# A change to a kernel

A Trainium2 kernel in raw Bass. Each change is traced through the code before it is run; then its result is given, and at the end why.

## The inputs

From the reference program:

~~~python
kernel_name = 'mk_vit_tower_d1_tok_img1024_r4_061dac'
~~~

The reference program's inputs, by name, type and shape:

~~~text
x: float32 [32, 3, 96, 96]
L0_tok_W: float32 [256, 768]
L0_tok_b: float32 [256]
L0_tok_cls_token: float32 [1, 1, 256]
L0_tok_pos_enc: float32 [1, 37, 256]
L0_attn_Wq: float32 [256, 256]
L0_attn_Wk: float32 [256, 256]
L0_attn_Wo: float32 [256, 256]
L0_attn_U_b: float32 [256, 64]
L0_attn_V_b: float32 [256, 64]
L0_attn_W_b: float32 [256, 64]
L0_attn_bias_b: float32 [256]
L0_attn_U_t: float32 [256, 64]
L0_attn_V_t: float32 [256, 64]
L0_attn_W_t: float32 [256, 64]
L0_attn_X_t: float32 [256, 64]
L0_attn_bias_t: float32 [256]
L0_attn_alpha: float32 []
L0_ffn_w_router: float32 [256, 8]
L0_ffn_b_router: float32 [8]
L0_ffn_w1: float32 [8, 256, 1024]
L0_ffn_b1: float32 [8, 1024]
L0_ffn_w2: float32 [8, 1024, 256]
L0_ffn_b2: float32 [8, 256]
~~~

## The kernel

This version passes the check below. Parts that the changes do not touch are left out, as marked.

~~~python
import concourse.bass as bass
from concourse import mybir
from contextlib import ExitStack
import numpy as np
B, CH, IMG, PATCH = 32, 3, 96, 16
NP_ = IMG // PATCH
T = NP_ * NP_ + 1
N = B * T
D = 256
KD = D // 128
R = 64
NE, F = 8, 1024
KF = F // 128
CAP = max(1, int(1.25 * N / NE))
SLOT_TILES = 2
PAIRS = KF // 2
SL = CAP + CAP % 2
ST = 96
SIZES = [min(ST, SL - s * ST) for s in range(SLOT_TILES)]
TT = 128
NT = -(-N // TT)
LAST = N - (NT - 1) * TT
KP = CH * PATCH * PATCH // 128
GROUPS = [(0, 3), (3, 3), (6, 2), (8, 2)]
HEADS = [(0, 3), (3, 3), (6, 4)]
HELD = 1
PICKS = [range(1), range(1, 6), range(6, NT)]
BRIDGES = {('slots', 2): 2}
WARM_UP = 6
CHOICES = [(0, 3), (3, 3), (6, 4)]
ENDS = [0] + [-(-(t0 + n) * TT // T) for t0, n in HEADS[:2]] + [B]
PATCHES = list(zip(ENDS[:-1], ENDS[1:]))
NP2 = T - 1
FIRST = PATCHES[0][1] * NP2
PIECES = [(0, 1), (1, 3), (3, KP)]
SPLIT = (1, 2)
INSIDE = KP // 2 - 1
WIDTHS = [min(N, (t0 + n) * TT) - t0 * TT for t0, n in HEADS]
WIDE = max(PATCHES[g][1] - PATCHES[g][0] for g in SPLIT) * NP2
EPS = 1e-5
VECS = T + 4
READ = NE + 1
HALF = D // 2
ROW = D + READ
STRIDES = {3: ROW, 2: 512}
FLOOR = -87.5
SC = NE * SLOT_TILES
PARTS = 3
ID_SUM = 2
ID_PARTS = ID_SUM + 1
EVEN_ROWS = 16
NOWHERE = 1000.0
def layout(*widths):
    ends = np.cumsum(widths)
    return [slice(int(e - w), int(e)) for w, e in zip(widths, ends)]
C_WR1, C_ID, C_WR0, C_SCALE, C_NEG, C_IOTA, C_IDS, C_TRASH, C_EPS = layout(
    READ, 128, READ, T, TT, SL + 1, ID_SUM * NT, SC, 1)
A_WQ, A_WK, A_WO, A_V, A_W, A_U, A_X = layout(KD * D, KD * D, KD * D, KD * 2 * R, KD * 2 * R,
                                              KD * (2 * R + 1), KD * 2 * R)
V_VEC, V_B1, V_B2, V_WR, V_ALPHA, V_BR = layout(KD * VECS, NE * KF, NE * KD, KD * NE, 1, NE)
def constants():
# ... lines 62 to 73 left out
    return c
def even_runs(rows):
    whole = rows // EVEN_ROWS * EVEN_ROWS
    return [(0, whole), (whole, rows)] if whole < rows else [(0, rows)]
def blocks(a):
    return a.reshape(-1, 128, a.shape[-1]).transpose(1, 0, 2).reshape(128, -1)
def vit_block(nc, first, patches, const, vectors, attn, w1, w2, b2_rows, xrows, out):
    f32r = mybir.dt.float32r
    f32, bf16, i32, u32 = mybir.dt.float32, mybir.dt.bfloat16, mybir.dt.int32, mybir.dt.uint32
    ALU, ACT, AX = mybir.AluOpType, mybir.ActivationFunctionType, mybir.AxisListType
    with ExitStack() as ctx:
        def sb(name, shape, dt=f32):
            return ctx.enter_context(nc.sbuf_tensor(name, shape, dt))
        def sem(name):
            return ctx.enter_context(nc.semaphore(name))
# ... lines 89 to 95 left out
        def wide(ap, k=KD):
            return ap.rearrange("p (k n) -> p k n", k=k)
        def grid(row, tiles, k, n, p=TT):
            return row.rearrange("p (a b n) -> p a b n", a=1, b=1).broadcast_to((p, tiles, k, n))
        def spread(per_choice, tiles, n, p=TT):
            return per_choice.rearrange("p t (k a) -> p t k a", a=1).broadcast_to((p, tiles, 2, n))
# ... lines 102 to 122 left out
        prod = sb("prod", [128, N])
        xn = sb("xn", [TT, NT, D])
        h2 = sb("h2", [TT, NT, D + 2 * READ])
        onehot = sb("onehot", [TT, NT, SL])
        rows_in = [sb(f"rows_in{q}", [ST, SLOT_TILES, D]) for q in range(2)]
        def held(i, k):
            return first_t[:, :, :].rearrange("p k d -> p (k d)")[:, i * SL:(i + k) * SL].rearrange("p (k s) -> p k s", k=k)
# ... lines 130 to 132 left out
        def in_parts(n):
            return [wide(flat_parts[:, i * KD * WIDTHS[n]:(i + 1) * KD * WIDTHS[n]]) for i in range(2)]
# ... lines 135 to 145 left out
        m_h, m_l = (sb(n, [128, 3, KD, 2 * R], f32r) for n in ("m_h", "m_l"))
        uw = sb("uw", [128, ROW])
        u_scale = sb("u_scale", [128, 1])
        bias_o = sb("bias_o", [128, KD])
# ... lines 150 to 167 left out
        which = sb("which", [TT, NT, 8], u32)
# ... lines 169 to 196 left out
        ps = ctx.enter_context(nc.psum_tensor("ps", [128, 8 * 512], f32))
        def bank(b):
            return ps[:, b * 512:(b + 1) * 512]
        UP_BANKS = (0, 1, 2, 3)
        IN_BANK = 5
        MARKS_BANK = 6
        DOWN_BANKS = (4, 7)
# ... lines 204 to 214 left out
        psum_filled = sem("psum_filled")
        dve_drained = sem("dve_drained")
        act_drained = sem("act_drained")
        dve_step = sem("dve_step")
        var_ready, std_ready = sem("var_ready"), sem("std_ready")
        squared = sem("squared")
        stats1_ready, stats2_ready = sem("stats1_ready"), sem("stats2_ready")
        rows_stored = [sem(f"rows_stored{g}") for g in range(len(GROUPS))]
        out_stored = sem("out_stored")
        added = sem("added")
# ... lines 225 to 229 left out
        w2_in = [sem(f"w2_in{q}") for q in range(2)]
        first_w1_in, first_w2_in = sem("first_w1_in"), sem("first_w2_in")
        onehot_ready, picked = sem("onehot_ready"), sem("picked")
        slots_placed, slots_found = sem("slots_placed"), sem("slots_found")
        places_known, rows_marked = sem("places_known"), sem("rows_marked")
        marks_ready, marks_looked, src_ready, dst_ready = (
            sem(n) for n in ("marks_ready", "marks_looked", "src_ready", "dst_ready"))
        gathered = [sem(f"gathered{q}") for q in range(2)]
        in_turned, buf_ready, half_ready = sem("in_turned"), sem("buf_ready"), sem("half_ready")
        up_done, hid_ready, down_done, out_t_ready = (
            sem(n) for n in ("up_done", "hid_ready", "down_done", "out_t_ready"))
        out_turned, out_s_ready = sem("out_turned"), sem("out_s_ready")
        logits_read, biases_ready = sem("logits_read"), sem("biases_ready")
        slots_known = sem("slots_known")
        w2_high, w2_split = sem("w2_high"), sem("w2_split")
        hid_high, hid_split, low_read = sem("hid_high"), sem("hid_split"), sem("low_read")
        prepared = sem("prepared")
        last_b2_in = sem("last_b2_in")
        A, B_, C, E = range(len(GROUPS))
        UNITS = [("proj", A, 0), ("mac", 0, 2), ("uw", 0, 1), ("norm1", A, 0), ("proj", B_, 3), ("uw2", 0, 1),
                 ("norm1", B_, 3), ("xn_t", A, 1), ("proj", C, 2), ("a", A, 0), ("norm1", C, 1), ("xn_t", B_, 3),
                 ("zc", A, 2), ("zc", B_, 3), ("xn_t", C, 1), ("a", B_, 2), ("z", C, 0), ("zc", C, 0), ("norm2", A, 3),
                 ("a", C, 1), ("norm2", B_, 2), ("norm2", C, 3), ("slots", 0, 0), ("norm2", E, 1), ("pick", 0, 2), ("slots", 1, 0),
                 ("pick", 1, 2), ("slots", 2, 1), ("pick", 2, 2)]
        PLACE = {(kind, n): u for u, (kind, n) in enumerate(unit[:2] for unit in UNITS if unit[0] != "pick")}
        PICK_SLOT = 2
        HALVES_BEFORE = {("z", C): A}
        DVE_ORDER = [("proj", A), ("uw", 0), ("proj", B_), ("stats1", B_), ("xn_low", A), ("rstd1", B_), ("proj", C),
                     ("stats1", C), ("xn_low", B_), ("rstd1", C), ("sums", A), ("sums", B_), ("xn_low", C), ("prod", A),
                     ("prod", B_), ("sums", C), ("prod", C), ("rstd2", A), ("choose", 0), ("place", 0), ("count", 0),
                     ("rstd2", B_), ("choose", 1), ("rstd2", C),
                     ("place", 1), ("rstd2", E), ("choose", 2), ("below", 0), ("place", 2), ("count", 1), ("count", 2)]
        ACT_ORDER = [("mac", 0), ("root1", A), ("norm1", A), ("uw2", 0), ("m_high", 0), ("xn_high", A), ("root1", B_),
                     ("norm1", B_), ("xn_high", B_), ("root1", C), ("norm1", C), ("xn_high", C), ("keep2", A),
                     ("squares2", A), ("root2", A), ("keep2", B_),
                     ("squares2", B_), ("root2", B_), ("keep2", C), ("squares2", C), ("root2", C), ("keep2", E),
                     ("squares2", E), ("root2", E), ("rows2", C), ("rows2", E), ("exp", 0)]
        POOL_ROWS = (A, B_)
        POOL_TILES = 3
        STORE_ORDER = [("keep2", A), ("keep2", B_), ("rows2", A), ("keep2", C), ("rows2", B_), ("keep2", E), ("rows2", C),
                       ("rows2", E)]
        EARLY = [("stats1", A), ("rstd1", A)]
        LAST_READ = {"proj": "proj", "uw": "uw", "uw2": "uw2", "z": "sums", "zc": "sums", "xn_t": "xn_low", "a": "prod", "slots": "count",
                     "norm2": "keep2", "mac": "mac", "norm1": "norm1"}
        def last_read(kind, n):
            return LAST_READ[kind], n
        READS = [last_read(kind, n) for kind, n, _ in UNITS if kind != "pick"]
        READS += [step for step in ACT_ORDER if step[0] == "rows2"]
        DVE_READS = [step for step in DVE_ORDER if step in READS]
        ACT_READS = [step for step in ACT_ORDER if step in READS]
        def drained(eng, kind, n):
            done(eng, last_read(kind, n))
        def done(eng, step):
            if step[0] == "rows2" and step[1] in POOL_ROWS:
                eng.wait_ge(rows_made, POOL_ROWS.index(step[1]) + 1)
            elif step in DVE_READS:
                eng.wait_ge(dve_drained, DVE_READS.index(step) + 1)
            else:
                eng.wait_ge(act_drained, ACT_READS.index(step) + 1)
        def nth(order, kinds, step):
            return [s for s in (EARLY if order is DVE_ORDER else []) + order if s[0] in kinds].index(step) + 1
        def slot(kind, n):
            s = next(unit[2] for unit in UNITS if unit[:2] == (kind, n))
            return ps[:, s * 1024:(s + 1) * 1024]
        def slots_at(n):
            at = n % 2 * 512
            return slot("slots", n)[0:TT, at:at + CHOICES[n][1] * NE]
        pick_slot = wide(ps[:, PICK_SLOT * 1024:(PICK_SLOT + 1) * 1024])[:, :, 0:SL]
        def filled(eng, kind, n):
            eng.wait_ge(psum_filled, PLACE[kind, n] + 1)
            return slots_at(n) if kind == "slots" else slot(kind, n)
        def rows_of(t):
            return TT if t < NT - 1 else LAST
        def patch_cols(g):
            a, b = PATCHES[g]
            return KP * (a * NP2 - FIRST), KP * (b * NP2 - FIRST)
        def row_start(n, i):
            return i * STRIDES[GROUPS[n][1]]
        def tile_parts(a, b):
            return [(TT, a, b)] if b < NT else [(TT, a, NT - 1), (LAST, NT - 1, NT)]
        def head_of(g):
            return min(g, C)
        def head_cols(h):
            t0, n = HEADS[h]
            return t0 * TT, min(N, (t0 + n) * TT)
        def patch_width(g):
            return (PATCHES[g][1] - PATCHES[g][0]) * NP2
        def raw_patches(g):
            return wide(patch_t[:, slice(*patch_cols(g))], KP)
        def halves(row):
            return row.rearrange("p (h d) -> p h d", h=2)
        def both_halves(row):
            return row[:, 0:2 * (HALF + READ)].rearrange("p (h d) -> p h d", h=2)[:, :, 0:HALF]
        def normal_rows(eng, g):
            t0, n = GROUPS[g]
            for t in range(t0, t0 + n):
                r = rows_of(t)
                dst, src = halves(xn[0:r, t]), both_halves(h2[0:r, t])
                mul, add = rstd[0:r, NT + t:NT + t + 1], nmr[0:r, NT + t:NT + t + 1]
                if g in POOL_ROWS:
                    ins = eng.tensor_scalar(dst, src, mul, add, ALU.mult, ALU.add)
                else:
                    ins = eng.activation(dst, src, ACT.Identity, bias=add, scale=mul)
            return ins
        block = ctx.enter_context(nc.Block())
        @block.sync
        def _(sp):
# ... lines 337 to 346 left out
            def load_w1(e, into, landed):
                sp.dma_start(into, w1[e].rearrange("(k p) f -> p k f", p=128)).then_inc(landed, 16)
            def load_w2(e, into, landed):
                sp.dma_start(into, w2[e].rearrange("(k p) d -> p k d", p=128)).then_inc(landed, 16)
# ... lines 351 to 356 left out
            for s, size in enumerate(SIZES):
                sp.dma_start(out[N + s * ST:N + s * ST + size], zeros[0:size, :]).then_inc(out_stored, 16)
            def store_rows(dram, rows, t0, n, stored):
                whole = n - (t0 + n == NT)
                for a, b in even_runs(TT):
                    sp.dma_start(dram[t0 * TT:(t0 + whole) * TT].rearrange("(t p) d -> p t d", p=TT)[a:b],
                                 rows[a:b, t0:t0 + whole]).then_inc(stored, 16)
                if whole < n:
                    for a, b in even_runs(LAST):
                        sp.dma_start(dram[N - LAST + a:N - LAST + b], rows[a:b, NT - 1]).then_inc(stored, 16)
            drained(sp, "uw", 0)
            drained(sp, "mac", 0)
# ... lines 369 to 372 left out
            for step in STORE_ORDER:
                if step[0] == "rows2":
                    done(sp, step)
                    store_rows(xrows, xn, *GROUPS[step[1]], rows_stored[step[1]])
                elif step[0] == "keep2":
                    done(sp, step)
                    for h in range(2):
                        at = h * (HALF + READ)
                        store_rows(out[:, h * HALF:(h + 1) * HALF], h2[:, :, at:at + HALF], *GROUPS[step[1]], out_stored)
            def load_behind(e, q):
                sp.wait_ge(up_done, (e - 1) * PAIRS)
                load_w1(e, w1_s[q], w1_in[q])
                sp.wait_ge(down_done, (e - 1) * KD)
                load_w2(e, w2_s[q], w2_in[q])
# ... lines 387 to 395 left out
        def _(pool):
# ... lines 397 to 401 left out
            def by_image(ap):
                return ap.rearrange("p (b t) -> p b t", t=T)
            images = by_image(same_image[:, :])
            pool.memset(images[:, :, 0:1], 0.0).then_inc(pool_set, 1)
            pool.memset(images[:, :, 1:T], 1.0).then_inc(pool_set, 1)
            pool.memset(h2[:, NT - 1, HALF:HALF + READ], 0.0).then_inc(pool_set, 1)
            pool.memset(squares[:, NT - 1:NT], 0.0).then_inc(pool_set, 1)
            pool.memset(xn[:, NT - 1], 0.0).then_inc(pool_set, 1)
            pool.memset(at_p[:, NT - 1], 0.0).then_inc(pool_set, 1)
            pool.wait_ge(const_in, 16)
            pool.tensor_copy(by_image(z_s[:, :]), scale.rearrange("p (b t) -> p b t", b=1).broadcast_to((128, B, T))
                             ).then_inc(pool_step, 1)
            def add_bias(n):
                c0, c1 = head_cols(n)
                drained(pool, "proj", n)
                for k in range(KD):
                    ins = pool.tensor_scalar(hb_t[:, k, c0:c1], h_t[:, k, c0:c1], bias_o[:, k:k + 1], None, ALU.add)
                ins.then_inc(biased, 1)
# ... lines 420 to 426 left out
            pool.wait_ge(m_split, 3)
            add_bias(B_)
            add_bias(C)
            pool.wait_ge(biased, len(HEADS))
            for n in range(len(HEADS)):
                c0, c1 = head_cols(n)
                pool.wait_ge(z_summed, nth(DVE_ORDER, ("sums",), ("sums", n)))
                pool.tensor_tensor(z_s[R:, c0:c1], z_run[R:, c0:c1], z_s[R:, c0:c1], ALU.mult).then_inc(pool_step, 1)
                pool_steps += 1
# ... lines 436 to 439 left out
            def make_rows(n):
                pool.wait_ge(stats2_ready, nth(DVE_ORDER, ("rstd2",), ("rstd2", n)))
                normal_rows(pool, n).then_inc(rows_made, 1)
            make_rows(A)
            make_rows(B_)
            pool.wait_ge(slots_placed, 1)
            for t in range(POOL_TILES):
# ... lines 447 to 449 left out
            def gather(e, q):
                if e > SLOT_TILES:
                    pool.wait_ge(in_turned, e - 2)
                for s in range(SLOT_TILES):
                    c = e * SLOT_TILES + s
                    pool.indirect_dma_start(
                        out=rows_in[q][0:SIZES[s], s, :], out_offset=None, in_=xrows[:, :],
                        in_offset=bass.IndirectOffsetOnAxis(ap=src_row[0:SIZES[s], c:c + 1], axis=0),
                    ).then_inc(gathered[q], 16)
            def add_out(e, q):
                if e == 0:
                    pool.wait_ge(out_stored, 16 * (len(SIZES) + 2 * (len(GROUPS) * len(even_runs(TT)) + len(even_runs(LAST)))))
                else:
                    pool.wait_ge(added, e * 16 * SLOT_TILES)
                pool.sem_inc(out_free, 1)
                for s in range(SLOT_TILES):
# ... lines 466 to 471 left out
                    ).then_inc(added, 16)
            for g, (t0, n) in enumerate(GROUPS):
                pool.wait_ge(rows_stored[g], 16 * (len(even_runs(TT)) + (t0 + n == NT) * len(even_runs(LAST))))
            pool.memset(spare[:, :], 0.0)
            pool.wait_ge(src_ready, 1)
            gather(1, 1)
            gather(2, 0)
            pool.wait_ge(dst_ready, 1)
            for e in range(1, NE):
                add_out(e - 1, (e - 1) % 2)
                if e + 2 < NE:
                    gather(e + 2, e % 2)
            add_out(NE - 1, (NE - 1) % 2)
        @block.scalar
        def _(act):
            def copy(dst, src):
                return act.activation(dst, src, ACT.Copy)
            def take_roots(kind, g):
                base = 0 if kind == "root1" else NT
                if kind == "root1":
                    act.wait_ge(var_ready, nth(DVE_ORDER, ("stats1",), ("stats1", g)))
                    for r, a, b in tile_parts(HEADS[g][0], sum(HEADS[g])):
                        ins = act.activation(std[0:r, a:b], mv[0:r, a:b, 1], ACT.Sqrt, bias=eps_col[0:r])
                else:
                    act.wait_ge(squared, nth(ACT_ORDER, ("squares2",), ("squares2", g)))
                    a, b = GROUPS[g][0], sum(GROUPS[g])
                    ins = act.activation(std[:, base + a:base + b], squares[:, a:b], ACT.Sqrt, bias=eps_col, scale=1.0 / D)
                ins.then_inc(std_ready, 1)
            def keep2(n):
                t0, c = GROUPS[n]
                p = filled(act, "norm2", n)
                for r, a, b in tile_parts(t0, t0 + c):
                    at = row_start(n, a - t0)
                    if b - a == 1:
                        ins = copy(h2[0:r, a, 0:ROW], p[0:r, at:at + ROW])
                    else:
                        rows = p[0:r, at:at + row_start(n, b - a)].rearrange("p (t d) -> p t d", t=b - a)
                        ins = copy(h2[0:r, a:b, 0:ROW], rows[:, :, 0:ROW])
                ins.then_inc(act_drained, 1)
            def sum_squares(g):
                done(act, ("keep2", g))
                drained(act, "xn_t", head_of(g))
                t0, n = GROUPS[g]
                for t in range(t0, t0 + n):
                    r = rows_of(t)
                    ins = act.activation(halves(xn[0:r, t]), both_halves(h2[0:r, t]), ACT.Square,
                                         bias=h2[0:r, t, HALF + NE:HALF + READ], scale=-1.0,
                                         accum_out=squares[0:r, t:t + 1])
                ins.then_inc(squared, 1)
            def norm1(g):
                p = slot("norm1", g)
                t0, n = HEADS[g]
                for i in range(n):
                    t = t0 + i
                    r = rows_of(t)
                    ins = act.activation(xn[0:r, t], p[0:r, i * D:(i + 1) * D], ACT.Identity,
                                         bias=nmr[0:r, t:t + 1], scale=rstd[0:r, t:t + 1])
                ins.then_inc(act_drained, 1)
            def rows2(g):
                act.wait_ge(stats2_ready, nth(DVE_ORDER, ("rstd2",), ("rstd2", g)))
                normal_rows(act, g).then_inc(act_drained, 1)
            act.wait_ge(pool_set, 2)
            act.activation(idle[:, :], zeros[0:1, 0:1], ACT.Sqrt)
            for i, (a, b) in enumerate(PIECES):
                act.wait_ge(first_in[i], 16)
                copy(tok_h[:, a:b], tok_wt[:, a:b]).then_inc(tok_high, 1)
            def patches_high(g, inside=None):
                act.wait_ge(patch_in[g], 16)
                for k in range(KP):
                    if g != SPLIT[0] and k < KP - 1:
                        act.wait_ge(patch_used, (SPLIT.index(g) - 1) * (KP - 1) + k + 1)
                    elif g != SPLIT[0]:
                        act.wait_ge(psum_filled, PLACE["proj", g - 1] + 1)
                    copy(patch_h[:, k, 0:patch_width(g)], raw_patches(g)[:, k]).then_inc(patch_high, 1)
                    if k == inside:
                        act.wait_ge(const_in, 16)
                        take_roots("root1", A)
            patches_high(SPLIT[0])
            for kind, n in ACT_ORDER:
                if kind == "mac":
                    p = filled(act, kind, n)
                    copy(m_a[:, :, :], p[:, 0:256].rearrange("p (k r) -> p k r", k=KD))
                    copy(m_c[:, :, :], p[:, 256:512].rearrange("p (k r) -> p k r", k=KD)).then_inc(act_drained, 1)
                    patches_high(SPLIT[1], inside=INSIDE + 1)
                elif kind in ("root1", "root2"):
                    if (kind, n) != ("root1", A):
                        take_roots(kind, n)
                elif kind == "m_high":
                    drained(act, "mac", 0)
                    for m, factor in enumerate((m_a, m_c, xt_pad)):
                        copy(m_h[:, m], factor[:, :, :]).then_inc(m_high, 1)
                elif kind == "norm1":
                    if n == C:
                        act.wait_ge(pool_set, 10)
                    act.wait_ge(stats1_ready, nth(DVE_ORDER, ("rstd1",), ("rstd1", n)))
                    norm1(n)
                elif kind == "xn_high":
                    p = filled(act, "xn_t", n).rearrange("p (k s) -> p k s", k=KD)
                    copy(xn_parts[n][0], p[:, :, 0:WIDTHS[n]]).then_inc(xn_high, 1)
                elif kind == "squares2":
                    sum_squares(n)
                elif kind == "keep2":
                    keep2(n)
                elif kind == "rows2":
                    rows2(n)
                elif kind == "uw2":
                    p = filled(act, kind, n)
                    act.wait_ge(dve_step, 1)
                    act.activation(uw[:, :], p[:, 0:ROW], ACT.Copy, scale=u_scale[:, 0:1]).then_inc(act_drained, 1)
                elif kind == "exp":
                    act.wait_ge(below_ready, 1)
                    act.activation(expd[:, :, :], below[:, :, :], ACT.Exp).then_inc(exp_ready, 1)
            act.activation(idle[:, :], eps_col[0:1], ACT.Gelu)
            act.wait_ge(picked, KD)
            copy(buf_t[0][:, 1:], pick_slot[:, 1:]).then_inc(half_ready, 1)
            act.wait_ge(places_known, 1)
            act.activation(row_marks, at_q, ACT.Copy, scale=ids[:, 0:1]).then_inc(rows_marked, 1)
            def hidden(e, q, pair):
                if pair == 0:
                    act.wait_ge(biases_ready, e + 1)
                act.wait_ge(up_done, e * PAIRS + pair + 1)
                for f in (2 * pair, 2 * pair + 1):
                    ins = act.activation(hid[:, f, :], bank(UP_BANKS[pair])[:, (f % 2) * SL:(f % 2 + 1) * SL], ACT.Gelu,
                                         bias=b1_cur[q][:, f:f + 1])
                ins.then_inc(hid_ready, 1)
            def split_w2_high(e, q):
                act.wait_ge(w2_in[q], 8 * (e + q))
                for pair in range(PAIRS):
                    f = slice(2 * pair, 2 * pair + 2)
                    copy(w2_h[q][:, f], w2_s[q][:, f]).then_inc(w2_high, 1)
            def read_low(e):
                for k in range(KD):
                    act.wait_ge(down_done, e * KD + k + 1)
                    copy(out_low[:, k], bank(DOWN_BANKS[k])[:, SL:2 * SL]).then_inc(low_read, 1)
            def weigh(e, q):
                act.wait_ge(out_turned, e + 1)
                act.wait_ge(coef_ready, e + 1)
                act.wait_ge(out_free, e + 1)
                for s, size in enumerate(SIZES):
                    ins = act.activation(out_s[q][0:size, s, :], bank(6)[0:size, s * D:(s + 1) * D], ACT.Copy,
                                         scale=coef_cur[q][0:size, s:s + 1])
                ins.then_inc(out_s_ready, 1)
# ... lines 614 to 630 left out
        def _(dve):
            steps = [0]
            def step(ins):
                steps[0] += 1
                ins.then_inc(dve_step, 1)
                dve.wait_ge(dve_step, steps[0])
            def stats1(g):
                t0, n = HEADS[g]
                p = filled(dve, "norm1", g)
                for i in range(n):
                    r = rows_of(t0 + i)
                    ins = dve.bn_stats(bn[0:r, t0 + i], p[0:r, i * D:(i + 1) * D])
                step(ins)
                for i in range(n):
                    ins = dve.bn_aggr(mv[0:rows_of(t0 + i), t0 + i], bn[0:rows_of(t0 + i), t0 + i])
                ins.then_inc(var_ready, 1)
            def spread_rows(kind, g):
                base = 0 if kind == "rstd1" else NT
                dve.wait_ge(std_ready, nth(ACT_ORDER, ("root1", "root2"), ("root1" if kind == "rstd1" else "root2", g)))
                t0, c = (HEADS if kind == "rstd1" else GROUPS)[g]
                parts = tile_parts(t0, t0 + c) if kind == "rstd1" else [(TT, t0, t0 + c)]
                for r, a, b in parts:
                    ins = dve.reciprocal(rstd[0:r, base + a:base + b], std[0:r, base + a:base + b])
                step(ins)
                if kind == "rstd2":
                    for r, a, b in parts:
                        for t in range(a, b):
                            dve.scalar_tensor_tensor(logit[0:r, t], h2[0:r, t, HALF:HALF + NE], rstd[0:r, NT + t:NT + t + 1],
                                                     b_router_s[0:r], ALU.mult, ALU.add)
                for r, a, b in parts:
                    mean = mv[0:r, a:b, 0] if kind == "rstd1" else h2[0:r, a:b, HALF + NE]
                    ins = dve.scalar_tensor_tensor(nmr[0:r, base + a:base + b], mean, -1.0,
                                                   rstd[0:r, base + a:base + b], ALU.mult, ALU.mult)
                ins.then_inc(stats1_ready if kind == "rstd1" else stats2_ready, 1)
            dve.wait_ge(vec_in, 16)
            dve.wait_ge(pool_set, 7)
# ... lines 667 to 672 left out
            def set_bias():
                dve.wait_ge(attn_in, 16)
                dve.scalar_tensor_tensor(u_cat[:, :, 2 * R], vec_t[:, :, T + 3], alpha_s, vec_t[:, :, T + 2],
                                         ALU.mult, ALU.add).then_inc(bias_ready, 1)
# ... lines 677 to 681 left out
            def patches_low(g, stats_behind=None, rest_behind=None):
                for k in range(KP):
                    dve.wait_ge(patch_high, SPLIT.index(g) * KP + k + 1)
                    w = patch_width(g)
                    dve.tensor_tensor(patch_l[:, k, 0:w], raw_patches(g)[:, k], patch_h[:, k, 0:w], ALU.subtract
                                      ).then_inc(patch_split, 1)
                    if k == stats_behind:
                        stats1(A)
                    if k == rest_behind:
                        spread_rows("rstd1", A)
            def set_prefix():
                dve.wait_ge(const_in, 16)
                dve.tensor_copy(neg_prefix[:, :], cst[0:TT, C_NEG]).then_inc(prepared, 1)
            def per_token(c, n):
                return c.rearrange("p (t a) -> p t a", a=1).broadcast_to((TT, NT, n))
            def choose(g):
                t0, n = CHOICES[g]
                tiles = range(t0, t0 + n)
                ts = slice(t0, t0 + n)
                top1 = top2[:, ts, 0:1].broadcast_to((TT, n, NE))
                dve.wait_ge(stats2_ready, max(nth(DVE_ORDER, ("rstd2",), ("rstd2", m)) for m, (first, _) in enumerate(GROUPS)
                                              if first in tiles))
                for t in tiles:
                    ins = dve.max(top2[:, t], logit[:, t])
                step(ins)
                dve.scalar_tensor_tensor(floored[:, ts], top1, FLOOR, logit[:, ts], ALU.add, ALU.max)
                step(dve.scalar_tensor_tensor(top2[:, ts, 1], top2[:, ts, 0], FLOOR, top2[:, ts, 1], ALU.add, ALU.max))
                for t in tiles:
                    ins = dve.max_index(which[:, t], top2[:, t], floored[:, t])
                step(ins)
                step(dve.tensor_tensor(is_one[:, ts], grid(iota_slot[:, 0:NE], n, 2, NE), spread(which[:, ts, 0:2], n, NE),
                                       ALU.is_equal))
                dve.tensor_tensor(chosen[:, ts], is_one[:, ts, 0], is_one[:, ts, 1], ALU.add).then_inc(chosen_ready, 1)
            def slots_of(g):
                return slots_at(g).rearrange("p (t e) -> p t e", e=NE)
            def place(g):
                t0, n = CHOICES[g]
                ts = slice(t0, t0 + n)
                filled(dve, "slots", g)
                step(dve.scalar_tensor_tensor(place0[:, ts], slots_of(g)[:, :, 0], 1.0, chosen[:, ts, 0], ALU.add, ALU.mult))
                for t in range(t0, t0 + n):
                    dve.tensor_scalar(onehot[:, t], iota_slot[:, 1:SL + 1], place0[:, t:t + 1], None, ALU.is_equal
                                      ).then_inc(onehot_ready, 1)
            def count(g):
                t0, n = CHOICES[g]
                ts = slice(t0, t0 + n)
                dve.tensor_tensor(by_expert[:, ts], is_one[:, ts],
                                  slots_of(g).rearrange("p t (a e) -> p t a e", a=1).broadcast_to((TT, n, 2, NE)),
                                  ALU.mult).then_inc(dve_drained, 1)
            def know():
                drained(dve, "slots", len(CHOICES) - 1)
                dve.tensor_reduce(slot_of[:, :], by_expert[:, :], AX.X, ALU.add).then_inc(slots_known, 1)
            def running_sums(n):
                c0, c1 = head_cols(n)
                p = filled(dve, "z" if n == C else "zc", n)
                w = c1 - c0
                before, same = (0.0, 0.0), same_image[:, c0:c1]
                if n:
                    before = (z_run[R:, c0 - 1:c0], c_run[:, c0 - 1:c0])
                    dve.wait_ge(z_summed, nth(DVE_ORDER, ("sums",), ("sums", n - 1)))
                    drained(dve, "zc", n - 1)
                dve.tensor_tensor_scan(z_run[R:, c0:c1], same[R:], p[R:, 0:w], before[0], ALU.mult, ALU.add
                                       ).then_inc(z_summed, 1)
                filled(dve, "zc", n)
                dve.tensor_tensor_scan(c_run[:, c0:c1], same, p[:, 512:512 + w], before[1], ALU.mult, ALU.add
                                       ).then_inc(dve_drained, 1)
            def multiply(n):
                c0, c1 = head_cols(n)
                dve.wait_ge(scaled, n + 1)
                dve.tensor_tensor(prod[:, c0:c1], filled(dve, "a", n)[:, 0:c1 - c0], prod[:, c0:c1], ALU.mult
                                  ).then_inc(dve_drained, 1)
            dve.tensor_copy(b1_cur[0][:, :], b1_t[:, 0:KF])
            dve.tensor_copy(b2_cur[0][:, :], b2_t[:, 0:KD]).then_inc(biases_ready, 1)
            for kind, n in DVE_ORDER:
                if kind == "uw":
                    patches_low(SPLIT[0])
                    p = filled(dve, kind, n)
                    both = wide(p[:, 0:512])
                    dve.tensor_copy(uw_t, both[:, :, 0:2 * R])
                    dve.wait_ge(const_in, 16)
                    for k in range(KD):
                        dve.tensor_tensor(wr_c[k][:, 0:NE], wr_s[:, k], p[:, 512:512 + NE], ALU.subtract)
                    dve.tensor_copy(bias_o[:, :], both[:, :, 2 * R]).then_inc(dve_drained, 1)
                    patches_low(SPLIT[1], stats_behind=INSIDE - 1, rest_behind=INSIDE + 1)
                    set_prefix()
                elif kind == "proj":
                    p = filled(dve, kind, n)
                    b0, b1_ = PATCHES[n]
                    nb = b1_ - b0
                    for k in range(KD):
                        dst = h_t[:, k, b0 * T:b1_ * T].rearrange("p (b t) -> p b t", t=T)[:, :, 1:T]
                        src = p[:, k * 512:k * 512 + nb * NP2].rearrange("p (b t) -> p b t", t=NP2)
                        ins = dve.tensor_tensor(dst, src, table[:, k:k + 1, 1:T].broadcast_to((128, nb, NP2)), ALU.add)
                    ins.then_inc(dve_drained, 1)
                elif kind == "stats1":
                    stats1(n)
                elif kind in ("rstd1", "rstd2"):
                    spread_rows(kind, n)
                elif kind == "xn_low":
                    p = filled(dve, "xn_t", n).rearrange("p (k s) -> p k s", k=KD)[:, :, 0:WIDTHS[n]]
                    dve.wait_ge(xn_high, n + 1)
                    high, low = xn_parts[n]
                    dve.tensor_tensor(low, p, high, ALU.subtract).then_inc(dve_drained, 1)
                elif kind == "sums":
                    running_sums(n)
                elif kind == "prod":
                    multiply(n)
                elif kind == "choose":
                    choose(n)
                elif kind == "place":
                    place(n)
                elif kind == "count":
                    count(n)
                elif kind == "below":
                    dve.tensor_tensor(below[:, :, 0:NE], logit[:, :, :], per_token(top2[:, :, 0], NE), ALU.subtract)
                    dve.tensor_tensor(below[:, :, NE:], top2[:, :, 0:2], per_token(top2[:, :, 0], 2), ALU.subtract
                                      ).then_inc(below_ready, 1)
            def marked(ins):
                steps[0] += 1
                ins.then_inc(dve_step, 1)
                return steps[0]
            def behind(n):
                dve.wait_ge(dve_step, n)
            def find_slots(a, b):
                for r, i, j in tile_parts(a, b):
                    if i < j:
                        dve.tensor_tensor(at_p[0:r, i:j], grid(iota_slot[0:r, 0:ST], j - i, 2, ST, r),
                                          spread(slot_p[0:r, i:j], j - i, ST, r), ALU.is_equal)
            def part_of(c):
                return marked(dve.tensor_copy(parts[:, :, :, c], weight[:, :, :]))
            def rest_after(c):
                return marked(dve.tensor_tensor(weight[:, :, :], weight[:, :, :], parts[:, :, :, c], ALU.subtract))
            def read_marks():
                dve.wait_ge(marks_looked, 1)
                taken = bank(MARKS_BANK)[0:ST, 0:SC]
                part = [bank(MARKS_BANK)[0:ST, (ID_PARTS + c) * SC:(ID_PARTS + c + 1) * SC] for c in range(PARTS)]
                with nc.allow_low_precision(reason="two whole numbers that sum to a row's number"):
                    dve.tensor_reduce(src_row[:, :], bank(MARKS_BANK)[0:ST, SC:ID_PARTS * SC].rearrange("p (c q) -> p q c", c=ID_SUM),
                                      AX.X, ALU.add).then_inc(src_ready, 1)
# ... lines 821 to 827 left out
            def take_in(e, q, first=False):
                if first:
                    dve.wait_ge(picked, 1)
                    src = pick_slot
                else:
                    dve.wait_ge(in_turned, e)
                    src = wide(bank(IN_BANK)[:, 0:KD * SL])
                half = slice(0, 1 if first else KD)
                dve.tensor_copy(buf_t[q][:, half], src[:, half]).then_inc(buf_ready, 1)
                if not first:
                    load_biases(e, q)
            def load_biases(e, q):
                dve.tensor_copy(b1_cur[q][:, :], b1_t[:, bass.ds(e * KF, KF)])
                dve.tensor_copy(b2_cur[q][:, :], b2_t[:, bass.ds(e * KD, KD)]).then_inc(biases_ready, 1)
            def split_hidden(e):
                for pair in range(PAIRS):
                    f = slice(2 * pair, 2 * pair + 2)
                    dve.wait_ge(hid_ready, e * PAIRS + pair + 1)
                    dve.tensor_copy(hid_hl[:, f, 0], hid[:, f]).then_inc(hid_high, 1)
                    dve.wait_ge(hid_high, (e - 1) * PAIRS + pair + 1)
                    dve.tensor_tensor(hid_hl[:, f, 1], hid[:, f], hid_hl[:, f, 0], ALU.subtract).then_inc(hid_split, 1)
            def split_w2_low(e, q, pairs):
                for pair in pairs:
                    f = slice(2 * pair, 2 * pair + 2)
                    dve.wait_ge(w2_high, (e - 1) * PAIRS + pair + 1)
                    dve.tensor_tensor(w2_l[q][:, f], w2_s[q][:, f], w2_h[q][:, f], ALU.subtract).then_inc(w2_split, 1)
            def read_both(e, q):
                for k in range(KD):
                    dve.wait_ge(low_read, (e - 1) * KD + k + 1)
                    ins = dve.scalar_tensor_tensor(out_t[:, k, :], bank(DOWN_BANKS[k])[:, 0:SL], b2_cur[q][:, k:k + 1],
                                                   out_low[:, k], ALU.add, ALU.add)
                ins.then_inc(out_t_ready, 1)
            def read_out(e, q):
                for k in range(KD):
                    dve.wait_ge(down_done, e * KD + k + 1)
                    ins = dve.tensor_scalar(out_t[:, k, :], bank(DOWN_BANKS[k])[:, 0:SL], b2_cur[q][:, k:k + 1],
                                            None, ALU.add)
                ins.then_inc(out_t_ready, 1)
# ... lines 866 to 933 left out
            def last_coef(s, size):
                c = (NE - 1) * SLOT_TILES + s
                return coef[0:size, c:c + 1]
# ... lines 937 to 947 left out
        def _(pe):
            def look_up(dst):
                pe.wait_ge(marks_ready, 1)
                pe.wait_ge(slots_found, 2 * POOL_TILES)
                pe.wait_ge(rows_marked, 1)
                pe.wait_ge(pool_set, 11)
                for t in range(NT):
                    for k in range(2):
                        ins = pe.matmul(dst, at_p[:, t, k, :], marks[:, t, k].rearrange("p c q -> p (c q)"),
                                        start=t + k == 0, stop=t == NT - 1 and k == 1)
                ins.then_inc(marks_looked, 1)
            def pick(g):
                if g < len(PICKS) - 1:
                    pick_tiles(PICKS[g], range(KD))
                    return
                for k in range(KD):
                    pick_tiles(PICKS[g], [k]).then_inc(picked, 1)
            def pick_tiles(tiles, halves):
                for t in tiles:
                    for m, (first, _n) in enumerate(GROUPS):
                        if t == first:
                            done(pe, ("rows2", m))
                    pe.wait_ge(onehot_ready, t + 1)
                    for k in halves:
                        ins = pe.matmul(pick_slot[:, k, :], xn[:, t, k * 128:(k + 1) * 128], onehot[:, t, :],
                                        start=t == 0, stop=t == NT - 1)
                return ins
            def factor_product(dst, n, m):
                high, low = xn_parts[n]
                for i, (w, x) in enumerate(((m_h, high), (m_l, high), (m_h, low))):
                    for k in range(KD):
                        ins = pe.matmul(dst[:, 0:WIDTHS[n]], w[:, m, k, :], x[:, k, :], start=i + k == 0, stop=i == 2 and k == KD - 1)
                return ins
            def claim(u):
                before = [v for v in range(u) if UNITS[v][2] == UNITS[u][2] and UNITS[v][0] not in ("slots", "pick", "z")]
                if before:
                    drained(pe, *UNITS[before[-1]][:2])
            pe.wait_ge(pool_set, 1)
            for _ in range(WARM_UP):
                pe.matmul(slot("uw", 0)[:, 0:128], mean_mat[:, :], mean_mat[:, :], start=True, stop=True)
            def bridge(products, spare):
                for _ in range(products):
                    pe.matmul(spare, mean_mat[:, :], mean_mat[:, :], start=True, stop=True)
            def rows_turned(n):
                p = slot("norm1", n)
                pe.wait_ge(const_in, 16)
                pe.wait_ge(dve_step, 2)
                drained(pe, "proj", n)
                t0, c = HEADS[n]
                for i in range(c):
                    r = rows_of(t0 + i)
                    cols = slice((t0 + i) * TT, (t0 + i) * TT + r)
                    for k in range(KD):
                        ins = pe.transpose(p[0:r, i * D + k * 128:i * D + (k + 1) * 128], h_t[:, k, cols], ident)
                return ins
            def into_row(p, n, i, a, b, left, right, first=False, last=False):
                r = rows_of(GROUPS[n][0] + i)
                edge = (row_start(n, i) + a) // 512 * 512 + 512 - row_start(n, i)
                for x, y in ((a, min(b, edge)), (edge, b)):
                    if x < y:
                        fresh = first and (row_start(n, i) + x) % 512 == 0
                        ins = pe.matmul(p[0:r, row_start(n, i) + x:row_start(n, i) + y], left, right[:, x - a:y - a],
                                        start=fresh, stop=last, skip_group_check=True)
                return ins
            def tiles_of(n):
                t0, c = GROUPS[n]
                return [(i, slice((t0 + i) * TT, (t0 + i) * TT + rows_of(t0 + i))) for i in range(c)]
            def residual_rows(n):
                p = slot("norm2", n)
                pe.wait_ge(biased, head_of(n) + 1)
                drained(pe, "uw", 0)
                for i, cols in tiles_of(n):
                    into_row(p, n, i, 0, HALF + READ, hb_t[:, 0, cols], mixed[0], first=True)
                    into_row(p, n, i, HALF, ROW, hb_t[:, 1, cols], mixed[1], first=True)
            def products_added(n):
                p = slot("norm2", n)
                drained(pe, "uw2", 0)
                done(pe, ("prod", head_of(n)))
                for i, cols in tiles_of(n):
                    ins = into_row(p, n, i, 0, ROW, prod[:, cols], uw, last=True)
                return ins
            def turned_back(n):
                p = slot("xn_t", n)
                drained(pe, "norm1", n)
                t0, c = HEADS[n]
                if n == C:
                    pe.wait_ge(pool_set, 10)
                for i in range(c):
                    for k in range(KD):
                        ins = pe.transpose(p[:, k * 512 + i * TT:k * 512 + (i + 1) * TT],
                                           xn[:, t0 + i, k * 128:(k + 1) * 128], ident)
                return ins
            for u, (kind, n, _slot) in enumerate(UNITS):
                if (kind, n) in (("norm1", A), ("norm1", B_), ("xn_t", A)):
                    continue
                if (kind, n) in HALVES_BEFORE:
                    claim(PLACE["norm2", HALVES_BEFORE[kind, n]])
                    residual_rows(HALVES_BEFORE[kind, n])
                claim(u)
# ... lines 1047 to 1071 left out
                elif kind == "proj":
                    nb = PATCHES[n][1] - PATCHES[n][0]
                    if n in SPLIT:
                        pe.wait_ge(tok_split, len(PIECES))
                        products = [(tok_h, patch_h), (tok_l, patch_h), (tok_h, patch_l)]
                        for k in range(KP):
# ... lines 1078 to 1087 left out
                            if (n, k) == (C, INSIDE):
                                claim(PLACE["norm1", B_])
                                rows_turned(B_).then_inc(psum_filled, 1)
                                claim(PLACE["xn_t", A])
                                turned_back(A).then_inc(psum_filled, 1)
# ... lines 1093 to 1134 left out
            def turn_in(e, q):
                pe.wait_ge(gathered[q], 16 * (e + q))
                for k in range(KD):
                    for s, size in enumerate(SIZES):
                        ins = pe.transpose(bank(IN_BANK)[:, k * SL + s * ST:k * SL + s * ST + size],
                                           rows_in[q][0:size, s, k * 128:(k + 1) * 128], ident[0:size, 0:size])
                ins.then_inc(in_turned, 1)
            def up(e, q, pair, reused):
                if pair == 0:
                    pe.wait_ge(w1_in[q] if reused else first_w1_in, 8 * (e + q) if reused else 16)
                    pe.wait_ge(buf_ready, e + 1)
                weights = w1_s[q] if reused else w1_first
                if reused:
                    pe.wait_ge(hid_ready, (e - 1) * PAIRS + pair + 1)
                for f in (2 * pair, 2 * pair + 1):
                    for k in range(KD):
                        ins = pe.matmul(bank(UP_BANKS[pair])[:, (f % 2) * SL:(f % 2 + 1) * SL], weights[:, k, f * 128:(f + 1) * 128],
                                        buf_t[q][:, k, :], start=k == 0, stop=k == KD - 1)
                ins.then_inc(up_done, 1)
            def up_first():
                pe.wait_ge(first_w1_in, 16)
                for k, f in ((0, 0), (0, 2), (1, 0), (1, 2), (0, 1), (1, 1), (0, 3), (1, 3)):
                    if (k, f) == (0, 0):
                        pe.wait_ge(buf_ready, 1)
                    if (k, f) == (1, 0):
                        pe.wait_ge(half_ready, 1)
                    ins = pe.matmul(bank(UP_BANKS[f // 2])[:, (f % 2) * SL:(f % 2 + 1) * SL], w1_first[:, k, f * 128:(f + 1) * 128],
                                    buf_t[0][:, k, :], start=k == 0, stop=k == KD - 1)
                    if k == KD - 1 and f % 2:
                        ins.then_inc(up_done, 1)
            def down(e, q, d, blocks):
                for f in blocks:
                    if d == 0 and f % 2 == 0:
                        pe.wait_ge(hid_ready, e * PAIRS + f // 2 + 1)
                    ins = pe.matmul(bank(DOWN_BANKS[d])[:, 0:SL], w2_first[:, f, d * 128:(d + 1) * 128], hid[:, f, :],
                                    start=f == 0, stop=f == KF - 1)
                if blocks[-1] == KF - 1:
                    ins.then_inc(down_done, 1)
# ... lines 1173 to 1185 left out
            def turn_out(e):
                pe.wait_ge(out_t_ready, e + 1)
                for s, size in enumerate(SIZES):
                    for k in range(KD):
                        ins = pe.transpose(bank(6)[0:size, s * D + k * 128:s * D + (k + 1) * 128],
                                           out_t[:, k, s * ST:s * ST + size], ident)
                ins.then_inc(out_turned, 1)
# ... lines 1193 to 1239 left out
def kernel(x, L0_tok_W, L0_tok_b, L0_tok_cls_token, L0_tok_pos_enc, L0_attn_Wq, L0_attn_Wk, L0_attn_Wo,
# ... lines 1241 to 1244 left out
    from concourse.bass_utils import run_bass_kernel_spmd
    def rows(*parts):
        return np.concatenate([np.asarray(p).reshape(-1, D) for p in parts])
    def wide(*parts):
        return np.concatenate([np.asarray(p) for p in parts], 1)
# ... lines 1250 to 1267 left out
    args = [nc.dram_tensor(name, a.shape, f32, kind="ExternalInput").ap() for name, a in arrays.items()]
    args.append(nc.dram_tensor("xrows", (N, D), f32).ap())
    args.append(nc.dram_tensor("out_rows", (N + SL, D), f32, kind="ExternalOutput").ap())
# ... lines 1271 to 1274 left out
~~~

## The check

Each version is built for the chip and then run in the instruction-level simulator with its race detector on. The run must end, and the outputs must be finite and agree with the reference within bounds. A version can fail by a data race, a semaphore race, a deadlock, NaN or inf, wrong values, a read of memory that it has not written, or a refusal by the build. The simulator fills memory that was never written with NaN and refuses most reads of bytes that still belong to an earlier tile.

## Change 1, to the kernel above

~~~diff
--- before.py
+++ after.py
@@ -257,14 +257,15 @@
         DVE_ORDER = [("proj", A), ("uw", 0), ("proj", B_), ("stats1", B_), ("xn_low", A), ("rstd1", B_), ("proj", C),
                      ("stats1", C), ("xn_low", B_), ("rstd1", C), ("sums", A), ("sums", B_), ("xn_low", C), ("prod", A),
                      ("prod", B_), ("sums", C), ("prod", C), ("rstd2", A), ("choose", 0), ("place", 0), ("count", 0),
-                     ("rstd2", B_), ("choose", 1), ("rstd2", C),
+                     ("rstd2", B_), ("means", C), ("choose", 1), ("rstd2", C), ("means", E),
                      ("place", 1), ("rstd2", E), ("choose", 2), ("below", 0), ("place", 2), ("count", 1), ("count", 2)]
         ACT_ORDER = [("mac", 0), ("root1", A), ("norm1", A), ("uw2", 0), ("m_high", 0), ("xn_high", A), ("root1", B_),
                      ("norm1", B_), ("xn_high", B_), ("root1", C), ("norm1", C), ("xn_high", C), ("keep2", A),
                      ("squares2", A), ("root2", A), ("keep2", B_),
-                     ("squares2", B_), ("root2", B_), ("keep2", C), ("squares2", C), ("root2", C), ("keep2", E),
-                     ("squares2", E), ("root2", E), ("rows2", C), ("rows2", E), ("exp", 0)]
+                     ("squares2", B_), ("root2", B_), ("squares2", C), ("root2", C),
+                     ("squares2", E), ("root2", E), ("keep2", C), ("keep2", E), ("rows2", C), ("rows2", E), ("exp", 0)]
         POOL_ROWS = (A, B_)
+        LATE = (C, E)
         POOL_TILES = 3
         STORE_ORDER = [("keep2", A), ("keep2", B_), ("rows2", A), ("keep2", C), ("rows2", B_), ("keep2", E), ("rows2", C),
                        ("rows2", E)]
@@ -274,7 +275,7 @@
         def last_read(kind, n):
             return LAST_READ[kind], n
         READS = [last_read(kind, n) for kind, n, _ in UNITS if kind != "pick"]
-        READS += [step for step in ACT_ORDER if step[0] == "rows2"]
+        READS += [step for step in ACT_ORDER if step[0] == "rows2"] + [step for step in DVE_ORDER if step[0] == "means"]
         DVE_READS = [step for step in DVE_ORDER if step in READS]
         ACT_READS = [step for step in ACT_ORDER if step in READS]
         def drained(eng, kind, n):
@@ -500,21 +501,27 @@
             def keep2(n):
                 t0, c = GROUPS[n]
                 p = filled(act, "norm2", n)
-                for r, a, b in tile_parts(t0, t0 + c):
-                    at = row_start(n, a - t0)
-                    if b - a == 1:
-                        ins = copy(h2[0:r, a, 0:ROW], p[0:r, at:at + ROW])
-                    else:
-                        rows = p[0:r, at:at + row_start(n, b - a)].rearrange("p (t d) -> p t d", t=b - a)
+                if n in LATE:
+                    for r, a, b in tile_parts(t0, t0 + c):
+                        for t in range(a, b):
+                            ins = copy(both_halves(h2[0:r, t]), both_halves(p[0:r, row_start(n, t - t0):]))
+                else:
+                    for r, a, b in tile_parts(t0, t0 + c):
+                        rows = p[0:r, row_start(n, a - t0):row_start(n, b - t0)].rearrange("p (t d) -> p t d", t=b - a)
                         ins = copy(h2[0:r, a:b, 0:ROW], rows[:, :, 0:ROW])
                 ins.then_inc(act_drained, 1)
             def sum_squares(g):
-                done(act, ("keep2", g))
+                if g in LATE:
+                    filled(act, "norm2", g)
+                    done(act, ("means", g))
+                else:
+                    done(act, ("keep2", g))
                 drained(act, "xn_t", head_of(g))
                 t0, n = GROUPS[g]
                 for t in range(t0, t0 + n):
                     r = rows_of(t)
-                    ins = act.activation(halves(xn[0:r, t]), both_halves(h2[0:r, t]), ACT.Square,
+                    row = slot("norm2", g)[0:r, row_start(g, t - t0):] if g in LATE else h2[0:r, t]
+                    ins = act.activation(halves(xn[0:r, t]), both_halves(row), ACT.Square,
                                          bias=h2[0:r, t, HALF + NE:HALF + READ], scale=-1.0,
                                          accum_out=squares[0:r, t:t + 1])
                 ins.then_inc(squared, 1)
@@ -529,6 +536,7 @@
                 ins.then_inc(act_drained, 1)
             def rows2(g):
                 act.wait_ge(stats2_ready, nth(DVE_ORDER, ("rstd2",), ("rstd2", g)))
+                done(act, ("keep2", g))
                 normal_rows(act, g).then_inc(act_drained, 1)
             act.wait_ge(pool_set, 2)
             act.activation(idle[:, :], zeros[0:1, 0:1], ACT.Sqrt)
@@ -731,6 +739,13 @@
             def know():
                 drained(dve, "slots", len(CHOICES) - 1)
                 dve.tensor_reduce(slot_of[:, :], by_expert[:, :], AX.X, ALU.add).then_inc(slots_known, 1)
+            def means(n):
+                t0, c = GROUPS[n]
+                p = filled(dve, "norm2", n)
+                for r, a, b in tile_parts(t0, t0 + c):
+                    rows = p[0:r, row_start(n, a - t0):row_start(n, b - t0)].rearrange("p (t d) -> p t d", t=b - a)
+                    ins = dve.tensor_copy(h2[0:r, a:b, HALF:HALF + READ], rows[:, :, HALF:HALF + READ])
+                ins.then_inc(dve_drained, 1)
             def running_sums(n):
                 c0, c1 = head_cols(n)
                 p = filled(dve, "z" if n == C else "zc", n)
@@ -782,6 +797,8 @@
                     dve.wait_ge(xn_high, n + 1)
                     high, low = xn_parts[n]
                     dve.tensor_tensor(low, p, high, ALU.subtract).then_inc(dve_drained, 1)
+                elif kind == "means":
+                    means(n)
                 elif kind == "sums":
                     running_sums(n)
                 elif kind == "prod":
~~~

### Trace

1. The diff, hunk by hunk.
 - `DVE_ORDER` gains `("means", C)` after `("rstd2", B_)` and `("means", E)` after `("rstd2", C)`. `ACT_ORDER` moves `keep2` C and E behind `("root2", E)`. `LATE = (C, E)` is new.
 - `READS` gains the two means steps, so `dve_drained` targets shift.
 - `keep2` copies only the two halves for LATE groups and drops its single-tile case.
 - `sum_squares` reads PSUM slots 3 (C) and 1 (E) and waits for `means`.
 - `rows2` waits for `keep2`.
 - `means` is a new DVE copy, PSUM to `h2[..., HALF:HALF+READ]`, with its dispatch.

2. Numbers. N = 32*37 = 1184, NT = 10, LAST = 32, SL = 186, READ = 9, ROW = 265, HALF = 128. `GROUPS[C]` = (6,2) and `GROUPS[E]` = (8,2), stride 512. A row is half 0 at 0:128, the read columns at 128:137, half 1 at 137:265. `h2` rows are 274 wide.

3. Shapes in `means`. For C, `tile_parts(6,8)` is [(128,6,8)]: `p[0:128, 0:1024]` split as t=2, d=512, columns 128:137, into `h2[0:128, 6:8, 128:137]`. For E, `tile_parts(8,10)` is [(128,8,9),(32,9,10)]; the second takes `p[0:32, 512:1024]`, t=1. Source and destination agree. The copy is fp32 with one PSUM input on VectorE, which the Trainium skill's PSUM page allows.

4. Shapes in `keep2` and `sum_squares`. `both_halves` needs 274 columns; `p[0:r, 0:]` has 1024 and `p[0:r, 512:]` has 512. It selects 0:128 and 137:265, giving [r,2,128], which matches `both_halves(h2[0:r, t])` and `halves(xn[0:r, t])`. Each row stays in one bank. For A and B, `tile_parts` gives one part of three tiles, `p[0:128, 0:795]` with d=265, so the removed single-tile case only served E, which is now LATE.

5. Are all of the old 265 columns of `h2` still written for C and E? `keep2` writes the halves and `means` the nine between. Tile 9 rows 32:128 of the read columns come from `pool.memset(h2[:, NT - 1, HALF:HALF + READ], 0.0)`, needed because `rstd2` reads all 128 partitions. Coverage is complete.

6. Can that Pool memset race with `means(E)`, which writes rows 0:32 of the same columns? Ahead of `means(E)`, DVE itself waits only `pool_set` 7. `norm1(C)`, which writes `xn` tile 9, waits 10, and `look_up`, which reads `at_p`, waits 11. The printed memset order then puts `h2` at 8, so DVE's own wait misses it. Formerly Act wrote these bytes after its wait for 10. Now `means(E)` begins with `filled(dve, "norm2", E)`. PE raises that count only after `turned_back(C)`, which has `pe.wait_ge(pool_set, 10)`; the unit `("xn_t", C, 1)` precedes `norm2` E. The memset is therefore ordered before the DVE write through PE.

7. Same-engine read after write on DVE: `rstd2` reads `h2[..., HALF:HALF+NE]` and the mean column, both now written by DVE. The Trainium skill's VectorE page warns that the drain alone does not make this safe. Here `spread_rows` waits `std_ready` for `root2` of the group. That follows `squared`, which follows `done(act, ("means", g))`, a wait on the increment of the last `means` copy. The read is behind a semaphore chain starting at the completed write.

8. Counting. `DVE_READS` is filtered from `DVE_ORDER`, and each step in it increments `dve_drained` once, in code order; `means` does so once, on its last copy. `("means", C)` falls after `count 0` and before `count 1`, in the list and in execution alike. `ACT_READS` is likewise ordered `keep2` C, `keep2` E, `rows2` C, `rows2` E. The `squared` sequence stays A, B, C, E. The `std_ready` sequence keeps its order, so `nth` still matches. `means` does not use `step`, so `dve_step` waits are unchanged.

9. Act reads. Squares C: `filled(act, "norm2", C)`, then the means wait, covering both the PSUM input and the `bias` column `h2[..., 136]`. `drained(act, "xn_t", ...)` still guards the overwrite of `xn`. `rows2` reads the halves that `keep2` wrote on the same engine; the added `done(act, ("keep2", g))` orders that. `rows2` overwrites squares' `xn` output after `stats2_ready`, which derives from `squared`.

10. Bank collisions. `means(C)` reads banks 6 and 7 while Act is at most at `squares2`/`root2` B on SBUF, because `squares2` C waits for it; Act's earlier PSUM read, `keep2` B, is in slot 2. `means(E)` reads banks 2 and 3 while Act may be reading 6 and 7 for squares C. Squares E and `keep2` E wait behind `means(E)`. DVE's `place` and `count` for 0 and 1 use banks 0 and 1. No pair shares a bank at once.

11. PSUM reuse with the later `keep2`. `("slots", 2, 1)` claims slot 1: the last listed earlier unit is `norm2` E, so PE waits for `keep2` E. On Act that follows `keep2` C and squares E, and squares E follows `means(E)`. Bank 6 is next written by `look_up`, which waits `rows_marked`, issued by Act after the whole loop. The bridge's target lies in unprinted lines, but `claim(u)` precedes the unit's unprinted branch, and that claim already covers `keep2` C. For bank 7, the final pick waits `rows2` C, itself behind `keep2` C, before the expert's products.

12. Deadlock. `means(C)` needs `norm2` C, which needs slot 3 drained by `keep2` A and `prod` C: both earlier. `means(E)` needs `norm2` E, after `slots` 0 on PE, whose inputs come from `choose` 0: earlier on DVE. Slot 1 is free for it after `prod` C. Act then runs squares E, root E, `keep2` C, `keep2` E and `rows2` C, whose `stats2_ready` needs only `rstd2` C. `place 1` needs `slots` 1, behind `pick` 0, which uses only tile 0, Pool's rows A and `place 0`, and whose claim of slot 2 waits for `keep2` B. `rstd2` E needs `root2` E, which needs only `means(E)`. `place 2` needs `slots` 2, which needs `keep2` E and `pick` 1, both reachable without it. No cycle forms.

13. Stores. SP's `keep2` C and E entries wait on recomputed Act indices and read only 0:128 and 137:265 of `h2`. They finish later but depend on nothing that waits for them in the loop; Act never waits on a `keep2` store before `weigh`. `add_out` still waits for the same total of `out_stored`.

14. Weighing. Values are unchanged: the same PSUM numbers feed the squares directly. The riskiest new access is DVE's write of tile 9's read columns against Pool's memset, closed by PE's `pe.wait_ge(pool_set, 10)` ahead of the `psum_filled` wait in `means`. The next is DVE reading its own `means` output, closed by `std_ready`. No fault was found, so the forecast is a pass.

Verdict before the run: it passes the check (chance of passing: 90 in 100).

### Result

The version passed the check.

## Why change 1 passed

A near version failed with a data race:

~~~text
RaceCondition: Single-core race (core 0)
READ(h2) without proper synchronization with prior op WRITE(h2) which is Activation instruction #56, but this READ is only synchronized with Activation instructions through #54.
Prior Instruction I-440 : ACT Activation wait:S[psum_filled]>=22 out=[dt.float32@h2_set+1644:[[2740, 128], [137, 2], [1, 128]]] in=[dt.float32@ps_set+3072:[[4096, 128], [137, 2], [1, 128]], 0, 1, 0] func=ActivationFunctionType.Copy 
[cut]
~~~

From that version to this one:

~~~diff
--- before.py
+++ after.py
@@ -537,4 +537,5 @@
             def rows2(g):
                 act.wait_ge(stats2_ready, nth(DVE_ORDER, ("rstd2",), ("rstd2", g)))
+                done(act, ("keep2", g))
                 normal_rows(act, g).then_inc(act_drained, 1)
             act.wait_ge(pool_set, 2)
~~~

The version passes. The change moves `("keep2", C)` and `("keep2", E)` behind the group's squares and root, which removes an ordering that `rows2` used to inherit. Before, `sum_squares` ran `done(act, ("keep2", g))`, so `stats2_ready` implied that `keep2` had completed. For LATE groups the squares now read PSUM and wait for `means`, so `stats2_ready` says nothing about the halves that `keep2` writes into `h2`.

`rows2` reads those halves in `normal_rows`. The added `done(act, ("keep2", g))` supplies the missing wait on `act_drained`.

The near version lacks only that line. Its message names the write: instruction I-440, an Activation Copy waiting for `psum_filled` 22, which is `PLACE["norm2", C] + 1`, into `h2_set+1644`. Since 1644 = 6 × 274, this is tile 6, the first tile of C. The line of the READ is cut, but the only printed readers of these bytes are `rows2(C)` and SP's stores, which wait for `keep2`, and the one line that differs stands in `rows2`. So the READ is that of `rows2(C)`, on Act like the write, synchronized only through #54 while the write is #56.

The deciding rule comes from the message: earlier issue on one engine did not count as synchronization. The Trainium skill's VectorE page likewise says a same-engine read after write needs more than the drain, with one ScalarE case measured. What the near version would do on a chip is not run.

The trace in hindsight. The forecast was right. Step 9 decided it: it asked what orders `rows2` after the moved `keep2` and closed it with the added `done`. Step 14 ranked the `pool_set` memset riskiest instead, but the near version shows a race at `keep2`.

Step 10 is false in "Act may be reading 6 and 7 for squares C": `("rstd2", C)` precedes `("means", E)` on DVE and waits for `std_ready` of `root2` C, so Act has finished squares C and waits for `means(E)`.

Step 6's position 8 for the `h2` memset is inferred, since earlier Pool lines are left out. Step 11's bridge target and next writer of bank 6, and step 13's claim that Act waits on no `keep2` store before `weigh`, also touch left-out lines. The run found no race or deadlock there.

To carry over. When a copy is moved behind the step whose wait used to imply its completion, check every later reader of the copied bytes, those on the same engine included, for a wait or an explicit drain that still implies its completion.
